# A change to a kernel

A Trainium2 kernel in raw Bass. Each change is traced through the code before it is run; then its result is given, and at the end why.

## The inputs

From the reference program:

~~~python
kernel_name = 'mk_prb_d1_jaxref_r8_406f87'
_drawn_inputs = setup_inputs
def setup_inputs(seed: int=0):
    np.random.seed(seed)
    _w = jnp.asarray
    def _L0_attn_setup():
        import jax, jax.numpy as jnp
        import numpy as np
        D_MODEL = 128
        H = 16
        BZ = 64
        key = jax.random.key(seed)
        ks = jax.random.split(key, 9)
        B, N = (4, 512)
        s = 1.0 / np.sqrt(D_MODEL)
        x = jax.random.normal(ks[0], (B, N, D_MODEL), jnp.float32)
        Wq = jax.random.normal(ks[1], (D_MODEL, D_MODEL), jnp.float32) * s
        Wk = jax.random.normal(ks[2], (D_MODEL, D_MODEL), jnp.float32) * s
        Wv = jax.random.normal(ks[3], (D_MODEL, D_MODEL), jnp.float32) * s
        Wo = jax.random.normal(ks[4], (D_MODEL, D_MODEL), jnp.float32) * s
        bq = jax.random.normal(ks[5], (D_MODEL,), jnp.float32) * 0.01
        bk = jax.random.normal(ks[6], (D_MODEL,), jnp.float32) * 0.01
        bv = jax.random.normal(ks[7], (D_MODEL,), jnp.float32) * 0.01
        bo = jax.random.normal(ks[8], (D_MODEL,), jnp.float32) * 0.01
        return {'x': x, 'Wq': Wq, 'bq': bq, 'Wk': Wk, 'bk': bk, 'Wv': Wv, 'bv': bv, 'Wo': Wo, 'bo': bo}
    _L0_attn_in = _L0_attn_setup()
    def _L0_ffn_setup():
        import jax, jax.numpy as jnp
        import numpy as np
        BS, L, D = (4, 256, 128)
        H, E, K = (8, 16, 2)
        HD = D // H
        I = 512 // H
        key = jax.random.key(seed)
        ks = jax.random.split(key, 10)
        s = lambda k, shp, fan: jax.random.normal(k, shp, jnp.float32) / np.sqrt(fan)
        return {'x': jax.random.normal(ks[0], (BS, L, D), jnp.float32), 'Wm': s(ks[1], (D, D), D), 'bm': jnp.zeros((D,), jnp.float32), 'expert_emb': jax.random.normal(ks[2], (HD, E), jnp.float32), 'W1': s(ks[3], (E, HD, I), HD), 'b1': jnp.zeros((E, I), jnp.float32), 'W2': s(ks[4], (E, I, HD), I), 'b2': jnp.zeros((E, HD), jnp.float32), 'Wo': s(ks[5], (D, D), D), 'bo': jnp.zeros((D,), jnp.float32)}
    _L0_ffn_in = _L0_ffn_setup()
    _d = {'L0_attn_x': _L0_attn_in['x'], 'L0_attn_Wq': _L0_attn_in['Wq'], 'L0_attn_bq': _L0_attn_in['bq'], 'L0_attn_Wk': _L0_attn_in['Wk'], 'L0_attn_bk': _L0_attn_in['bk'], 'L0_attn_Wv': _L0_attn_in['Wv'], 'L0_attn_bv': _L0_attn_in['bv'], 'L0_attn_Wo': _L0_attn_in['Wo'], 'L0_attn_bo': _L0_attn_in['bo'], 'L0_ffn_Wm': _L0_ffn_in['Wm'], 'L0_ffn_bm': _L0_ffn_in['bm'], 'L0_ffn_expert_emb': _L0_ffn_in['expert_emb'], 'L0_ffn_W1': _L0_ffn_in['W1'], 'L0_ffn_b1': _L0_ffn_in['b1'], 'L0_ffn_W2': _L0_ffn_in['W2'], 'L0_ffn_b2': _L0_ffn_in['b2'], 'L0_ffn_Wo': _L0_ffn_in['Wo'], 'L0_ffn_bo': _L0_ffn_in['bo']}
    _x0 = _d['L0_attn_x']
    _d['L0_attn_x'] = jax.random.normal(jax.random.fold_in(jax.random.key(seed), 1), (16, 512, 128), dtype=_x0.dtype)
    del _x0
    return _d
def setup_inputs(seed=0):
    import zlib
    import numpy as np
    out = dict(_drawn_inputs(seed))
    spreads = {'L0_ffn_bm': (0.0, 0.1),
     'L0_ffn_b1': (0.0, 0.1),
     'L0_ffn_b2': (0.0, 0.1),
     'L0_ffn_bo': (0.0, 0.1)}
    factors = {'L0_attn_bq': 38.231, 'L0_attn_bk': 64.0, 'L0_attn_bv': 5.843, 'L0_attn_bo': 6.164}
    for name, (base, spread) in spreads.items():
        noise = np.random.default_rng([zlib.crc32(name.encode()), seed]).standard_normal(out[name].shape)
        drawn = base * np.exp(spread * noise) if base else spread * noise
        out[name] = jnp.asarray(drawn.astype(out[name].dtype))
    for name, factor in factors.items():
        out[name] = (out[name] * factor).astype(out[name].dtype)
    return out
~~~

## The kernel

This version passes the check below. Parts that the changes do not touch are left out, as marked.

~~~python
from contextlib import ExitStack
import concourse.bass as bass
from concourse import mybir
F32 = mybir.dt.float32
BF16 = mybir.dt.bfloat16
U32 = mybir.dt.uint32
ALU = mybir.AluOpType
ACT = mybir.ActivationFunctionType
AX = mybir.AxisListType
B, N, D = 16, 512, 128
P = 128
NT = N // P
AH, AD = 16, 8
NG = AH // 2
BZ = 64
NBK = N // BZ
FH, FD = 8, 16
NE, HID = 16, 64
NTILE = NE * HID // P
EPS = 1e-5
SCALE = float(AD) ** -0.5
TERMS = [(0, 0), (0, 1), (0, 2), (1, 0), (1, 1), (2, 0)]
HEAD_DMAS = 2 * len(TERMS)
MXR = NG * NBK // 2
QK_ROWS = len(TERMS) * AD
HALF = 64
# ... lines 27 to 30 left out
GROUPS = FH * NTILE // 2
G_RING = 8
UNITS = [[(0, 0), (1, 128), (7, 320), (2, 512), (3, 768)], [(4, 0), (5, 256), (6, 512)]]
UNIT_WIDTH = [1024, 768]
# ... lines 35 to 40 left out
def key_range(i):
    if i == 0:
        return 0, N
# ... lines 44 to 58 stand in the diff
BEFORE_OUT_C = sum(k % 2 for gi in range(OUT_AT) for part in chunks_at(gi) for k in part)
class Count:
    def __init__(self):
        self.base, self.n = 0, 0
    def up(self, k=1):
        self.n += k
        return self.base + self.n
    @property
    def now(self):
        return self.base + self.n
def over_batches(eng, counts, prologue, body):
    prologue()
    before = [c.n for c in counts]
# ... lines 72 to 79 left out
    body(B - 2, True, False)
    body(B - 1, False, False)
def wait(eng, sem, value):
# ... lines 83 to 89 stand in the diff
        def ps(name, shape):
# ... lines 91 to 98 stand in the diff
        bo_sb = sb("bo", [P, D])
        emb_sb = sb("emb", [P, P])
        arena = sb("arena", [P, 2 * G_RING * 2 * N])
# ... lines 102 to 110 left out
        w1_st = sb("w1_st", [FFN_ROWS + 3, NE * HID], BF16)
        w2_sb = sb("w2", [P, NTILE, 32])
        b2_sb = sb("b2", [P, P])
# ... lines 114 to 120 stand in the diff
        idle = sb("idle", [P, 1])
        zero_col = sb("zero_col", [P, 1])
        stats = sb("stats", [P, NT, 6])
        mean_var = sb("mean_var", [P, NT, 2])
        var_eps = sb("var_eps", [P, NT])
        rstd = sb("rstd", [P, NT])
# ... lines 127 to 154 stand in the diff
        const_in = sem("const_in")
        made = sem("made")
        w1_split = sem("w1_split")
        w1_in = sem("w1_in")
        x_in, xr_in = sem("x_in"), sem("xr_in")
# ... lines 160 to 166 stand in the diff
        ring_full, ring_free = sem("ring_full"), sem("ring_free")
        u_full, u_free = sem("u_full"), sem("u_free")
# ... lines 169 to 176 stand in the diff
        x_rows = x.rearrange("(b t p) d -> b p t d", p=P, t=NT)
        out_rows = out.rearrange("(b t p) d -> b p t d", p=P, t=NT)
        loads = [
            (wm_sb[:, :], wm), (ident[:, :], ident_d), (wq_sb[:, :], wq), (wk_sb[:, :], wk),
            (bias3[:, 0:1], bq), (bias3[:, 1:2], bk), (bias3[:, 2:3], bm), (emb_sb[:, :], emb),
# ... lines 182 to 189 stand in the diff
        block = ctx.enter_context(nc.Block())
        @block.sync
        def _(sp):
            x_used, xr_used, c_seen, ring_seen = Count(), Count(), Count(), Count()
            q_s, k_s, t_s, g_s, m_s = Count(), Count(), Count(), Count(), Count()
            counts = [x_used, xr_used, c_seen, ring_seen, q_s, k_s, t_s, g_s, m_s]
            def load_x(b):
                wait(sp, xn_ready, x_used.now)
                x_used.up()
                sp.dma_start(xt[:, :, :], x_rows[b]).then_inc(x_in, 16)
            def restack_t():
# ... lines 201 to 207 stand in the diff
                        r = HALF * ab + AD * s
                        sp.dma_start(k_st[r:r + AD, ab, :, :],
                                     k_parts[HALF * ab:HALF * (ab + 1), part, :]).then_inc(k_in, 16)
            def restack_g():
                sp.wait_ge(g_split, g_s.up())
                for ab in range(2):
                    for part in range(3):
                        r = HALF * ab + NE * part
                        sp.dma_start(g_st[r:r + NE, :, :],
# ... lines 217 to 228 stand in the diff
                        r = HALF * ab + AD * s
                        sp.dma_start(k_dg[r:r + AD, :, N * ab:N * (ab + 1)],
                                     k_turned[HALF * ab:HALF * (ab + 1), part, :]).then_inc(kd_in, 16)
            def place_max():
                for h in range(2):
                    sp.wait_ge(m_split, m_s.up())
                    for ab in range(2):
                        for part in range(3):
                            r = HALF * ab + QK_ROWS + part
                            sp.dma_start(q_st[r:r + 1, 4 * h:4 * h + 4, :],
                                         m_parts[:, h, part, HALF * ab:HALF * (ab + 1)]).then_inc(m_in, 16)
                ring_seen.up(GROUPS + 2 * NG)
            def store(b, before):
                sp.wait_ge(c_free, c_seen.up(OUT_C + before))
                sp.dma_start(out_rows[b], y[:, :, :]).then_inc(y_out, 16)
            def prologue():
                load_x(0)
                for dst, src in loads:
                    sp.dma_start(dst, src).then_inc(const_in, 16)
                sp.wait_ge(made, N_MADE)
                for ab in range(2):
                    r = HALF * ab + QK_ROWS
                    sp.dma_start(k_dg[r:r + 3, :, N * ab:N * (ab + 1)], minus_d).then_inc(w1_in, 16)
                sp.wait_ge(w1_split, 1)
                for s, (_, part) in enumerate(TERMS):
                    sp.dma_start(w1_st[FD * s:FD * (s + 1), :], w1parts[0:FD, part, :]).then_inc(w1_in, 16)
                for part in range(3):
                    r = FFN_ROWS + part
# ... lines 257 to 263 stand in the diff
                c_seen.up(3 + CHUNK_C + 3)
            def body(b, more, more2):
                if more2:
                    load_x(b + 2)
                wait(sp, xb_ready, xr_used.now)
                xr_used.up()
# ... lines 270 to 276 stand in the diff
                store(b, BEFORE_OUT_C if more else 0)
                if more:
                    place_max()
                    c_seen.up(CHUNK_C - BEFORE_OUT_C + (3 if more2 else 0))
            over_batches(sp, counts, prologue, body)
            sp.wait_ge(y_out, 16 * B)
# ... lines 283 to 290 stand in the diff
            def power():
                pool.wait_ge(var_ready, var_s.up())
                nc.gpsimd.tensor_tensor(rstd[:, :], var_eps[:, :], minus_half[:, :], ALU.pow).then_inc(rstd_ready, 1)
            zeros = zero_col[:, :].broadcast_to([P, N])
            def split(src, parts, done):
                link(nc.gpsimd.tensor_tensor(parts[:, 0, :], src, zeros, ALU.add))
                link(nc.gpsimd.tensor_tensor(qk_tmp[:, :], src, parts[:, 0, :], ALU.subtract))
                link(nc.gpsimd.tensor_tensor(parts[:, 1, :], qk_tmp[:, :], zeros, ALU.add))
                nc.gpsimd.tensor_tensor(parts[:, 2, :], qk_tmp[:, :], parts[:, 1, :], ALU.subtract).then_inc(done, 1)
            def split_qk():
                wait(pool, q_in, q_in_s.now)
                q_in_s.up(HEAD_DMAS * 16)
                pool.wait_ge(c_free, c_s.up())
                split(q32[:, :], q_parts, q_split)
                pool.wait_ge(q_split, q_s.up())
                wait(pool, k_in, k_in_s.now)
                k_in_s.up(HEAD_DMAS * 16)
                pool.wait_ge(c_free, c_s.up())
                split(k32[:, :], k_parts, k_split)
                pool.wait_ge(k_split, k_s.up())
                wait(pool, kd_in, kd_in_s.now)
                kd_in_s.up(HEAD_DMAS * 16)
                for part in range(3):
                    ins = nc.gpsimd.tensor_tensor(
# ... lines 315 to 318 left out
            def gelu_phase(early):
                for j in range(FH):
                    pool.wait_ge(u_free, u_s.up(2))
                    nc.gpsimd.tensor_tensor(gated[:, 2 * j, :], gated[:, 2 * j, :], gated[:, 2 * j + 1, :],
                                            ALU.add).then_inc(halves_added, 1)
                    if early and j == 1:
                        power()
                c_s.up(CHUNK_C + (1 if early else 0))
            def prologue():
                nc.gpsimd.memset(zero_col[:, :], 0.0).then_inc(made, 1)
                nc.gpsimd.memset(minus_half[:, :], -0.5).then_inc(made, 1)
                nc.gpsimd.memset(q_st[:, :, :].bitcast(U32), 0).then_inc(made, 1)
                nc.gpsimd.memset(k_st[:, :, :, :].bitcast(U32), 0).then_inc(made, 1)
                nc.gpsimd.memset(k_dg[:, :, :].bitcast(U32), 0).then_inc(made, 1)
                pool.wait_ge(const_in, 16 * len(loads))
                pool.wait_ge(made, N_MADE)
                nc.gpsimd.tensor_tensor(bo_sb[:, :], bo_two[:, 0, :], bo_two[:, 1, :], ALU.add).then_inc(made, 1)
                pool.wait_ge(made, N_MADE + 1)
                power()
                c_s.up()
                split_qk()
# ... lines 340 to 348 stand in the diff
                    c_s.up(SUM_C + OUT_C)
                    u_s.up()
                    gelu_phase(more2)
            over_batches(pool, counts, prologue, body)
        @block.scalar
        def _(act):
            ring_s, l2_s, g_s, s_s, c_s, o1_s = (Count() for _ in range(6))
            counts = [ring_s, l2_s, g_s, s_s, c_s, o1_s]
            def take_xnT():
                act.wait_ge(s_full, s_s.up())
                nc.scalar.activation(xnT[:, :], s_bank[:, :], ACT.Identity).then_inc(s_free, 1)
            def gate_exp():
                act.wait_ge(s_free, s_s.up())
                nc.scalar.activation(pz[:, :], z[:, :], ACT.Exp).then_inc(pz_ready, 1)
            def take_q():
                act.wait_ge(c_full, c_s.up())
                nc.scalar.activation(q32[:, :], c_bank[:, :], ACT.Identity, bias=bq_scaled[:, :],
                                     scale=SCALE).then_inc(c_free, 1)
            def take_k():
                act.wait_ge(c_full, c_s.up())
                nc.scalar.activation(k32[:, :], c_bank[:, :], ACT.Identity, bias=bias3[:, 1:2]).then_inc(c_free, 1)
            def copy_gates(n):
                act.wait_ge(g_full, g_s.up())
                if n >= 2:
                    act.wait_ge(u_free, l2_s.now + n - 1)
                nc.scalar.activation(gates[:, n % 2, :], g_bank[:, :], ACT.Identity).then_inc(g_free, 1)
# ... lines 375 to 381 stand in the diff
                            act.wait_ge(u_full, l2_s.now + (gi - G_RING) // 2 + 1)
                        nc.scalar.activation(hid[:, gi % G_RING, :, :], ring[:, gi % 2, :, :],
# ... lines 384 to 391 stand in the diff
                    if early and gi == K_AT:
                        take_k()
                l2_s.up(2 * FH)
# ... lines 395 to 406 left out
            def body(b, more, more2):
                for g in range(NG):
                    for n in range(2):
                        act.wait_ge(ring_full, ring_s.up())
                        at = n * UNIT_WIDTH[0]
                        src = ring[:, n, :, :].rearrange("p a n -> p (a n)")[:, 0:UNIT_WIDTH[n]]
# ... lines 413 to 425 left out
        def _(dve):
            step = Count()
            x_s, r_s, sf, cf, uf, gf, pz_s = (Count() for _ in range(7))
            m_s, t_s, g_s, t_in_s, g_in_s, m_in_s, xb_s, y_s, comb_s, v_s, o_s = (Count() for _ in range(11))
            counts = [step, x_s, r_s, sf, cf, uf, gf, pz_s, m_s, t_s, g_s, t_in_s, g_in_s, m_in_s, xb_s, y_s,
                      comb_s, v_s, o_s]
            def link(ins):
                ins.then_inc(dve_done, 1)
                dve.wait_ge(dve_done, step.up())
# ... lines 435 to 475 left out
            def route():
# ... lines 477 to 492 left out
                nc.vector.tensor_tensor(by_expert(c1), by_expert(z2), per_head(5), ALU.mult).then_inc(gate_ready, 1)
            def take_gates():
                dve.wait_ge(s_full, sf.up())
                nc.vector.tensor_copy(gT32[:, :], s_bank[:, :]).then_inc(s_free, 1)
                dve.wait_ge(s_free, sf.now)
                wait(dve, g_in, g_in_s.now)
                g_in_s.up(16 * 6)
                split(gT32[:, :], g_parts, dve_tmp[:, :], g_split)
# ... lines 501 to 512 stand in the diff
                dve.wait_ge(full, cnt.up())
                for i, col, n, width in REDUCES[c]:
                    at = g % 4 * NBK + i
# ... lines 516 to 518 left out
                ins.then_inc(free, 1)
            def take_mT(h):
                rows = slice(0, MXR)
                dve.wait_ge(s_full, sf.up())
                nc.vector.tensor_copy(mT32[:, :], s_bank[rows, 0:P]).then_inc(s_free, 1)
                dve.wait_ge(s_free, sf.now)
                wait(dve, m_in, m_in_s.now)
                m_in_s.up(16 * 6)
                split(mT32[:, :], m_parts[:, h, :, :], m_tmp[:, :], m_split)
                dve.wait_ge(m_split, m_s.up())
            def gate_half(n):
                dve.wait_ge(g_free, gf.up())
                dve.wait_ge(u_full, uf.up())
                nc.vector.tensor_tensor(gated[:, n, :], u_bank[:, :], gates[:, n % 2, :], ALU.mult).then_inc(u_free, 1)
            def take_comb():
                dve.wait_ge(c_full, cf.up())
                nc.vector.tensor_copy(combT[:, :], c_bank[:, :]).then_inc(c_free, 1)
            def take_o(grp):
                bank, full, free = ((u_bank, u_full, u_free), (g_bank, g_full, g_free))[grp]
                dve.wait_ge(full, uf.up() if grp == 0 else gf.now)
                nc.vector.tensor_copy(o_sb[:, grp, :], bank[:, :]).then_inc(free, 1)
# ... lines 540 to 566 stand in the diff
                        norm_stats()
                    if early and gi == NORM_AT:
                        normalise()
                    if early and gi == TURN_AT:
                        sf.up()
# ... lines 572 to 580 stand in the diff
                        take_mT(MAX_AT.index(gi))
                    if early and gi == T_AT:
                        take_t()
                if early:
                    take_logits()
            def prologue():
                nc.vector.memset(t_st[:, :, :], 1.0).then_inc(made, 1)
                nc.vector.memset(g_st[:, :, :].bitcast(U32), 0).then_inc(made, 1)
                nc.vector.memset(v_dg[:, :, :, :], 0.0).then_inc(made, 1)
                nc.vector.memset(mx[0][:, :], 0.0)
                nc.vector.memset(mx[1][:, :], 0.0)
                dve.wait_ge(made, N_MADE)
                for ab in range(2):
                    rows = slice(HALF * ab, HALF * (ab + 1))
# ... lines 595 to 608 left out
            def body(b, more, more2):
                if more:
                    split_t()
# ... lines 612 to 637 stand in the diff
            def turn_xn():
                pe.wait_ge(xn_ready, xn_s.up())
                claim(s_free, s_uses)
# ... lines 641 to 644 left out
            def project_t():
                pe.wait_ge(s_free, xnT_at[0])
                project(wm_sb, c_bank, c_free, c_uses, c_full)
                t_at[0] = c_uses.now
            def project(weight, bank, free, uses, full):
                claim(free, uses)
                mm(bank[:, :], weight[:, :], xnT[:, :], start=True, stop=True).then_inc(full, 1)
            def logits():
                pe.wait_ge(c_free, t_at[0])
# ... lines 654 to 657 left out
            def turn_gates():
                pe.wait_ge(gate_ready, gate_s.up())
                claim(s_free, s_uses)
                for j in range(NT):
                    ins = nc.tensor.transpose(s_bank[:, j * P:(j + 1) * P], c1[:, j * P:(j + 1) * P], ident[:, :])
                ins.then_inc(s_full, 1)
            def values():
                claim(s_free, s_uses)
                for m in range(NBK):
                    for ab in range(2):
                        ins = mm(s_bank[HALF * ab:HALF * (ab + 1), m * HALF:(m + 1) * HALF],
                                 xnT[:, m * BZ:(m + 1) * BZ], wv_sb[:, HALF * ab:HALF * (ab + 1)], start=True, stop=True)
                ins.then_inc(s_full, 1)
            def score_chunk(g, c):
                bank, full, free, uses = ((s_bank, s_full, s_free, s_uses), (c_bank, c_full, c_free, c_uses))[c % 2]
                claim(free, uses)
                for i, col in CHUNKS[c]:
# ... lines 675 to 681 stand in the diff
                claim(s_free, s_uses)
                nc.tensor.transpose(s_bank[:, 0:P], mx[h][:, :], ident[:, :]).then_inc(s_full, 1)
            def hidden(gi):
                h = HEAD_ORDER[gi // 4]
                for a in range(2):
# ... lines 687 to 701 stand in the diff
            def combine():
                pe.wait_ge(halves_added, added_s.up(FH))
                claim(c_free, c_uses)
# ... lines 705 to 709 left out
                ins.then_inc(c_full, 1)
            def shifted(g, n):
                for m, col in UNITS[n]:
                    for lo, width in query_runs(m):
                        bank, c0 = col // N, col % N
# ... lines 715 to 718 left out
            def attend(grp, ms):
                if 0 in ms:
                    claim((u_free, g_free)[grp], (u_uses, g_uses)[grp])
                bank = (u_bank, g_bank)[grp]
                for m in ms:
                    for lo, width in query_runs(m):
                        n = next(k for k in range(2) if m in [a for a, _ in UNITS[k]])
                        col = dict(UNITS[n])[m] + n * UNIT_WIDTH[0]
                        off = 0 if lo == 0 else BZ
                        for q in range(4):
                            ins = mm(bank[32 * q:32 * (q + 1), lo:lo + width], v_dg[:, m, 4 * grp + q, :],
                                     prob_half[grp][:, q, col + off:col + off + width],
# ... lines 731 to 753 stand in the diff
                        if gi < 2:
                            if with_out:
                                pe.wait_ge(prob_ready, prob_s.now + gi - 1)
                        else:
# ... lines 758 to 786 stand in the diff
                        turn_max(MAX_AT.index(gi))
                    if early and gi == T_AT:
                        project_t()
# ... lines 790 to 796 left out
            def prologue():
                pe.wait_ge(const_in, 16 * len(loads))
                pe.wait_ge(made, N_MADE)
# ... lines 800 to 802 left out
                project(wq_sb, c_bank, c_free, c_uses, c_full)
                project(wk_sb, c_bank, c_free, c_uses, c_full)
                turn_gates()
# ... lines 806 to 811 stand in the diff
                        pe.wait_ge(m_in, m_s.up(16 * 6))
                    for n in range(2):
                        if g == 0:
                            pe.wait_ge(hid_ready, hid_s.now + n - 1)
                        else:
                            pe.wait_ge(prob_ready, prob_s.now + 2 * g + n - 1)
                        shifted(g, n)
                    if g == 1:
                        combine()
                    if g >= 4:
# ... lines 822 to 836 stand in the diff
    import ml_dtypes as _ml
    import numpy as _np
    import concourse.bacc as _bacc
# ... lines 840 to 842 left out
    f32 = _np.float32
    def pair_cols(w):
# ... lines 845 to 852 stand in the diff
    b2 = _np.zeros((2, NE, FH // 2, FH // 2, 2, FD), f32)
    for hp in range(FH // 2):
        for ab in range(2):
# ... lines 856 to 863 left out
    for ab in range(2):
        for part in range(3):
            for e in range(NE):
                gate_spread[ab, NE * part + e, ab, e // 8, e % 8, :] = 1
    head_sum = _np.zeros((NE // 2, FD, 2, 2, FD), f32)
# ... lines 869 to 886 stand in the diff
    nc = _bacc.Bacc("TRN2", target_bir_lowering=False, num_devices=1)
    feed, args = {}, []
# ... lines 889 to 896 left out
~~~

## The check

Each version is built for the chip and then run in the instruction-level simulator with its race detector on. The run must end, and the outputs must be finite and agree with the reference within bounds. A version can fail by a data race, a semaphore race, a deadlock, NaN or inf, wrong values, a read of memory that it has not written, or a refusal by the build. The simulator fills memory that was never written with NaN and refuses most reads of bytes that still belong to an earlier tile.

## Change 1, to the kernel above

~~~diff
--- before.py
+++ after.py
@@ -44,15 +44,16 @@
     return BZ * (i - 1), BZ * min(i + 2, NBK)
 CHUNKS = [[(0, 0)], [(1, 0), (2, 192), (7, 384)], [(3, 0), (4, 192)], [(5, 0), (6, 192)]]
 REDUCES = [[(0, 0, 1, 512)], [(1, 0, 2, 192), (7, 384, 1, 128)], [(3, 0, 2, 192)], [(5, 0, 2, 192)]]
-FIRST_CHUNK = 6
-MAX_AT = (19, GROUPS - 1)
-LAG = 5
-OUT_AT = 8
+FIRST_CHUNK = 5
+MAX_AT = (18, GROUPS - 2)
+SECOND_AT = [5 + 28 * n // 15 for n in range(2 * FH)]
+TURN_O_AT, TURN_BACK_AT, OUT_AT = 5, 7, 9
 STATS_AT, NORM_AT = 12, 17
-TURN_AT = GROUPS - 2
-T_AT, Q_AT, K_AT = GROUPS, GROUPS + 2, GROUPS + 3
+TURN_AT = GROUPS - 3
+T_AT, Q_AT, K_AT = GROUPS - 1, GROUPS, GROUPS + 1
+STEPS = GROUPS + 2
 OUT_S, CHUNK_S, GATES_S = 1, 2 * NG + 2, 1
-OUT_C, CHUNK_C, SUM_C = 2, 2 * NG, 1
+OUT_C, CHUNK_C, SUM_C = 3, 2 * NG, 1
 def chunks_at(gi):
     here = [k for k in range(4 * NG) if FIRST_CHUNK + 3 * k // 4 == gi]
     return here[:1], here[1:]
@@ -83,7 +84,7 @@
     if not (isinstance(value, int) and value <= 0):
         eng.wait_ge(sem, value)
 def program(nc, x, wq, bq, wk, bk, wv, bv, wo_a, wm, bm, emb, w1b1, w2, b2, wo_f, bo_a, bo_f,
-            ident_d, gate_spread_d, head_sum_d, den_spread_d, rank_d, minus_d, out):
+            ident_d, gate_spread_d, head_sum_d, rank_d, minus_d, out):
     with ExitStack() as ctx:
         def sb(name, shape, dt=F32):
             return ctx.enter_context(nc.sbuf_tensor(name, shape, dt))
@@ -91,8 +92,7 @@
             return ctx.enter_context(nc.psum_tensor(name, shape, F32))
         def sem(name):
             return ctx.enter_context(nc.semaphore(name))
-        wq_sb, wk_sb, wv_sb, wm_sb, wof_sb = (sb(n, [P, D]) for n in ("wq", "wk", "wv", "wm", "wof"))
-        woa_sb = sb("woa", [P, 2, D])
+        wq_sb, wk_sb, wv_sb, wm_sb, woa_sb, wof_sb = (sb(n, [P, D]) for n in ("wq", "wk", "wv", "wm", "woa", "wof"))
         bias3 = sb("bias3", [P, 3])
         bq_scaled = sb("bq_scaled", [P, 1])
         bv_sb = sb("bv", [P, D])
@@ -114,7 +114,6 @@
         ident = sb("ident", [P, P])
         gate_spread = sb("gate_spread", [P, 4, P], BF16)
         head_sum = sb("head_sum", [P, 2, 32])
-        den_spread = sb("den_spread", [P, P])
         rank = sb("rank", [P, NT * FH * NE])
         minus_half = sb("minus_half", [P, NT])
         xt = sb("xt", [P, NT, D])
@@ -127,28 +126,32 @@
         xn = sb("xn", [P, NT, D])
         xnT = sb("xnT", [P, N])
         q32, k32, t32, gT32 = (sb(n, [P, N]) for n in ("q32", "k32", "t32", "gT32"))
-        qk_tmp, dve_tmp = sb("qk_tmp", [P, N]), sb("dve_tmp", [P, N])
+        qk_tmp = sb("qk_tmp", [P, N])
         q_parts, k_parts, t_parts, g_parts = (sb(n, [P, 3, N], BF16) for n in
                                               ("q_parts", "k_parts", "t_parts", "g_parts"))
         k_turned = sb("k_turned", [P, 3, N], BF16)
         rt = [P, NT * FH * NE]
-        z, pz, c1, one1, z2, one2 = (sb(n, rt) for n in ("z", "pz", "c1", "one1", "z2", "one2"))
+        z, pz, c1, z2 = (sb(n, rt) for n in ("z", "pz", "c1", "z2"))
+        gates = sb("gates", [P, 2, N])
+        one1, one2 = gates[:, 0, :], gates[:, 1, :]
+        dve_tmp = z2
         top = sb("top", [P, 8, NT * FH])
         t_st = sb("t_st", [FFN_ROWS + 3, FH, N], BF16)
         g_st = sb("g_st", [P, FH // 2, N], BF16)
         q_st = sb("q_st", [P, NG, N], BF16)
+        q_ch = sb("q_ch", [P, NG, N], BF16)
         k_st = sb("k_st", [P, 2, NG, N], BF16)
         k_dg = sb("k_dg", [P, NG, 2 * N], BF16)
         v_dg = sb("v_dg", [P, NBK, NG, 32])
-        gates = sb("gates", [P, 2, N])
         mx = [sb(f"mx{h}", [P, P]) for h in range(2)]
         mT32, m_tmp = sb("mT32", [MXR, P]), sb("m_tmp", [MXR, P])
         m_parts = sb("m_parts", [MXR, 2, 3, P], BF16)
         combT = sb("combT", [P, N])
         o_sb = sb("o_sb", [P, 2, N])
-        rden = sb("rden", [P, 2, N])
+        rden = sb("rden", [P, 2, NT * 8])
+        o_tok = sb("o_tok", [P, NT, D])
+        oT = sb("oT", [P, N])
         xr = sb("xr", [P, NT, D])
-        xb = sb("xb", [P, NT, D])
         y = sb("y", [P, NT, D])
         ring = ps("ring", [P, 2, 2, N])
         u_bank, g_bank, s_bank, c_bank = (ps(n, [P, N]) for n in ("u_bank", "g_bank", "s_bank", "c_bank"))
@@ -160,7 +163,7 @@
         var_ready, rstd_ready, xn_ready = sem("var_ready"), sem("rstd_ready"), sem("xn_ready")
         q_split, k_split = sem("q_split"), sem("k_split")
         t_split, g_split, m_split = sem("t_split"), sem("g_split"), sem("m_split")
-        t_in, g_in, q_in, k_in, m_in = (sem(n) for n in ("t_in", "g_in", "q_in", "k_in", "m_in"))
+        t_in, g_in, q_in, qc_in, k_in, m_in = (sem(n) for n in ("t_in", "g_in", "q_in", "qc_in", "k_in", "m_in"))
         pz_ready = sem("pz_ready")
         gate_ready = sem("gate_ready")
         v_ready = sem("v_ready")
@@ -169,8 +172,7 @@
         g_full, g_free = sem("g_full"), sem("g_free")
         s_full, s_free = sem("s_full"), sem("s_free")
         c_full, c_free = sem("c_full"), sem("c_free")
-        hid_ready, gated_ready, prob_ready = sem("hid_ready"), sem("gated_ready"), sem("prob_ready")
-        comb_ready, o_ready, on_ready = sem("comb_ready"), sem("o_ready"), sem("on_ready")
+        hid_ready, prob_ready = sem("hid_ready"), sem("prob_ready")
         k_turn, kd_in, halves_added = sem("k_turn"), sem("kd_in"), sem("halves_added")
         xb_ready, y_out = sem("xb_ready"), sem("y_out")
         dve_done, act_done, pool_done = sem("dve_done"), sem("act_done"), sem("pool_done")
@@ -182,8 +184,8 @@
             (w1raw[:, :], w1b1), (rank[:, :], rank_d.broadcast_to([P, NT * FH * NE])),
             (wv_sb[:, :], wv), (bv_sb[:, :], bv.broadcast_to([P, D])),
             (w2_sb[:, :, :], w2), (b2_sb[:, :], b2), (gate_spread[:, :, :], gate_spread_d),
-            (head_sum[:, :, :], head_sum_d), (den_spread[:, :], den_spread_d),
-            (wof_sb[:, :], wo_f), (woa_sb[:, :, :], wo_a),
+            (head_sum[:, :, :], head_sum_d),
+            (wof_sb[:, :], wo_f), (woa_sb[:, :], wo_a),
             (bo_two[:, 0, :], bo_a.broadcast_to([P, D])), (bo_two[:, 1, :], bo_f.broadcast_to([P, D])),
         ]
         N_MADE = 8
@@ -201,7 +203,15 @@
                 sp.wait_ge(t_split, t_s.up())
                 for s, (part, _) in enumerate(TERMS):
                     sp.dma_start(t_st[FD * s:FD * (s + 1), :, :], t_parts[:, part, :]).then_inc(t_in, 16)
-            def restack_k():
+            def stack_q(stacked, done):
+                for ab in range(2):
+                    for s, (part, _) in enumerate(TERMS):
+                        r = HALF * ab + AD * s
+                        sp.dma_start(stacked[r:r + AD, :, :],
+                                     q_parts[HALF * ab:HALF * (ab + 1), part, :]).then_inc(done, 16)
+            def restack_chunks():
+                sp.wait_ge(q_split, q_s.up())
+                stack_q(q_ch, qc_in)
                 sp.wait_ge(k_split, k_s.up())
                 for ab in range(2):
                     for s, (_, part) in enumerate(TERMS):
@@ -217,12 +227,7 @@
                                      g_parts[HALF * ab:HALF * (ab + 1), part, :]).then_inc(g_in, 16)
             def restack_q():
                 wait(sp, ring_full, ring_seen.now)
-                sp.wait_ge(q_split, q_s.up())
-                for ab in range(2):
-                    for s, (part, _) in enumerate(TERMS):
-                        r = HALF * ab + AD * s
-                        sp.dma_start(q_st[r:r + AD, :, :],
-                                     q_parts[HALF * ab:HALF * (ab + 1), part, :]).then_inc(q_in, 16)
+                stack_q(q_st, q_in)
                 sp.wait_ge(k_turn, k_s.now)
                 for ab in range(2):
                     for s, (_, part) in enumerate(TERMS):
@@ -257,7 +262,7 @@
                     sp.dma_start(w1_st[r:r + 1, :], w1parts[FD:FD + 1, part, :]).then_inc(w1_in, 16)
                 load_x(1)
                 restack_t()
-                restack_k()
+                restack_chunks()
                 restack_g()
                 restack_q()
                 place_max()
@@ -270,7 +275,7 @@
                 sp.dma_start(xr[:, :, :], x_rows[b]).then_inc(xr_in, 16)
                 if more:
                     restack_t()
-                    restack_k()
+                    restack_chunks()
                     restack_g()
                     restack_q()
                 c_seen.up(SUM_C)
@@ -283,8 +288,8 @@
         @block.gpsimd
         def _(pool):
             step = Count()
-            var_s, q_s, k_s, xr_s, q_in_s, k_in_s, c_s, kd_in_s, u_s = (Count() for _ in range(9))
-            counts = [step, var_s, q_s, k_s, xr_s, q_in_s, k_in_s, c_s, kd_in_s, u_s]
+            var_s, q_s, k_s, xr_s, q_in_s, k_in_s, c_s, kd_in_s, u_s, y_s = (Count() for _ in range(10))
+            counts = [step, var_s, q_s, k_s, xr_s, q_in_s, k_in_s, c_s, kd_in_s, u_s, y_s]
             def link(ins):
                 ins.then_inc(pool_done, 1)
                 pool.wait_ge(pool_done, step.up())
@@ -340,9 +345,10 @@
                 gelu_phase(True)
             def body(b, more, more2):
                 pool.wait_ge(xr_in, xr_s.up(16))
-                pool.wait_ge(c_free, c_s.now)
+                wait(pool, y_out, y_s.now)
+                y_s.up(16)
                 for j in range(NT):
-                    ins = nc.gpsimd.tensor_tensor(xb[:, j, :], xr[:, j, :], bo_sb[:, :], ALU.add)
+                    ins = nc.gpsimd.tensor_tensor(y[:, j, :], xr[:, j, :], bo_sb[:, :], ALU.add)
                 ins.then_inc(xb_ready, 1)
                 if more:
                     split_qk()
@@ -375,7 +381,7 @@
             def gelu_phase(early):
                 s_s.up(CHUNK_S)
                 c_s.up(CHUNK_C)
-                for gi in range(GROUPS + LAG):
+                for gi in range(STEPS):
                     if gi < GROUPS:
                         act.wait_ge(ring_full, ring_s.up())
                         if gi >= G_RING and gi % 2 == 0:
@@ -384,8 +390,8 @@
                                              ACT.Gelu).then_inc(hid_ready, 1)
                     if early and gi == TURN_AT:
                         take_xnT()
-                    if gi >= LAG and (gi - LAG) % 2 == 0:
-                        copy_gates((gi - LAG) // 2)
+                    if gi + 1 in SECOND_AT:
+                        copy_gates(SECOND_AT.index(gi + 1))
                     if early and gi == Q_AT:
                         c_s.up()
                         take_q()
@@ -501,12 +507,12 @@
                 dve.wait_ge(g_split, g_s.up())
             def take_v():
                 dve.wait_ge(s_full, sf.up())
-                for m in range(NBK):
-                    for ab in range(2):
-                        rows = slice(HALF * ab, HALF * (ab + 1))
-                        src = s_bank[rows, m * HALF:(m + 1) * HALF].rearrange("p (g d) -> p g d", d=AD)
-                        bias = bv_sb[rows, HALF * ab:HALF * (ab + 1)].rearrange("p (g d) -> p g d", d=AD)
-                        ins = nc.vector.tensor_tensor(v_dg[rows, m, :, 16 * ab:16 * ab + AD], src, bias, ALU.add)
+                for ab in range(2):
+                    rows = slice(HALF * ab, HALF * (ab + 1))
+                    src = s_bank[rows, :].rearrange("p (m g d) -> p m g d", m=NBK, d=AD)
+                    bias = bv_sb[rows, HALF * ab:HALF * (ab + 1)].rearrange("p (g d) -> p g d", d=AD)
+                    ins = nc.vector.tensor_tensor(v_dg[rows, :, :, 16 * ab:16 * ab + AD], src,
+                                                  bias.unsqueeze(1).broadcast_to([HALF, NBK, NG, AD]), ALU.add)
                 ins.then_inc(s_free, 1)
             def take_max(g, c):
                 bank, full, free, cnt = ((s_bank, s_full, s_free, sf), (c_bank, c_full, c_free, cf))[c % 2]
@@ -540,27 +546,32 @@
             def normalise_o(grp):
                 bank, full, free, cnt = ((c_bank, c_full, c_free, cf), (s_bank, s_full, s_free, sf))[grp]
                 dve.wait_ge(full, cnt.up())
-                nc.vector.reciprocal(rden[:, grp, :], bank[:, :]).then_inc(free, 1)
-                dve.wait_ge(free, cnt.now)
-                nc.vector.tensor_tensor(o_sb[:, grp, :], o_sb[:, grp, :], rden[:, grp, :], ALU.mult).then_inc(on_ready, 1)
+                heads = bank[:, :].rearrange("p (j k r) -> p j k r", j=NT, r=16)
+                recip = rden[:, grp, :].rearrange("p (j k) -> p j k", j=NT)
+                link(nc.vector.reciprocal(recip, heads[:, :, :, AD]))
+                nc.vector.tensor_tensor(o_tok[:, :, HALF * grp:HALF * (grp + 1)].rearrange("p j (k d) -> p j k d", d=AD),
+                                        heads[:, :, :, 0:AD], recip.unsqueeze(3).broadcast_to([P, NT, 8, AD]),
+                                        ALU.mult).then_inc(free, 1)
+            def take_oT():
+                dve.wait_ge(c_full, cf.up())
+                nc.vector.tensor_copy(oT[:, :], c_bank[:, :]).then_inc(c_free, 1)
             def finish():
                 dve.wait_ge(xb_ready, xb_s.up())
-                wait(dve, y_out, y_s.now)
-                y_s.up(16)
                 dve.wait_ge(c_full, cf.up())
-                nc.vector.tensor_tensor(y[:, :, :].rearrange("p t d -> p (t d)"), c_bank[:, :],
-                                        xb[:, :, :].rearrange("p t d -> p (t d)"), ALU.add).then_inc(c_free, 1)
+                row = y[:, :, :].rearrange("p t d -> p (t d)")
+                nc.vector.tensor_tensor(row, c_bank[:, :], row, ALU.add).then_inc(c_free, 1)
             def gelu_phase(with_out, early):
-                half = 0
-                for gi in range(GROUPS + LAG):
+                for gi in range(STEPS):
                     if with_out and gi == 0:
                         normalise_o(0)
-                    if gi == 4:
+                    if gi == 3:
                         if with_out:
                             take_o(1)
                         take_v()
-                        if with_out:
-                            normalise_o(1)
+                    if with_out and gi == TURN_O_AT:
+                        normalise_o(1)
+                    if with_out and gi == TURN_BACK_AT:
+                        take_oT()
                     if with_out and gi == OUT_AT:
                         finish()
                     if early and gi == STATS_AT:
@@ -572,9 +583,8 @@
                     first, rest = chunks_at(gi)
                     for chunk in first:
                         take_max(chunk // 4, chunk % 4)
-                    if gi >= LAG and (gi - LAG) % 2 == 0:
-                        gate_half(half)
-                        half += 1
+                    if gi in SECOND_AT:
+                        gate_half(SECOND_AT.index(gi))
                     for chunk in rest:
                         take_max(chunk // 4, chunk % 4)
                     if gi in MAX_AT:
@@ -612,26 +622,28 @@
                     route()
                     cf.up(2)
                 take_comb()
+                if more:
+                    take_gates()
                 take_o(0)
                 if more:
-                    take_gates()
                     gf.up()
                     gelu_phase(True, more2)
                 else:
                     gf.up()
+                    normalise_o(0)
                     take_o(1)
-                    normalise_o(0)
                     normalise_o(1)
+                    take_oT()
                     finish()
             over_batches(dve, counts, prologue, body)
         @block.tensor
         def _(pe):
             mm = nc.tensor.matmul
-            xnT_at, t_at = [None], [None]
+            xnT_at, t_at, o1_at = [None], [None], [None]
             xn_s, s_uses, c_uses, u_uses, g_uses, ring_uses = (Count() for _ in range(6))
-            gate_s, hid_s, prob_s, added_s, t_in_s, g_in_s, q_s, k_s, m_s, kd_s, on_s = (Count() for _ in range(11))
+            gate_s, hid_s, prob_s, added_s, t_in_s, g_in_s, q_s, qc_s, k_s, m_s, kd_s = (Count() for _ in range(11))
             counts = [xn_s, s_uses, c_uses, u_uses, g_uses, ring_uses, gate_s, hid_s, prob_s, added_s, t_in_s, g_in_s,
-                      q_s, k_s, m_s, kd_s, on_s]
+                      q_s, qc_s, k_s, m_s, kd_s]
             def claim(free, uses):
                 wait(pe, free, uses.now)
                 uses.up()
@@ -675,7 +687,7 @@
                     lo, hi = key_range(i)
                     for ab in range(2):
                         ins = mm(bank[HALF * ab:HALF * (ab + 1), col:col + hi - lo],
-                                 q_st[:, g, i * BZ:(i + 1) * BZ], k_st[:, ab, g, lo:hi], start=True, stop=True)
+                                 q_ch[:, g, i * BZ:(i + 1) * BZ], k_st[:, ab, g, lo:hi], start=True, stop=True)
                 ins.then_inc(full, 1)
             def turn_max(h):
                 pe.wait_ge(c_free, c_uses.now)
@@ -687,15 +699,16 @@
                     t = 2 * (gi % 4) + a
                     ins = mm(ring[:, gi % 2, a, :], w1_st[:, t * P:(t + 1) * P], t_st[:, h, :], start=True, stop=True)
                 ins.then_inc(ring_full, 1)
-            def second(n):
+            def spread_gates(n):
                 h, u = HEAD_ORDER[n // 2], n % 2
                 claim(g_free, g_uses)
                 mm(g_bank[:, :], gate_spread[0:HALF + GATE_ROWS, 2 * (h % 2) + u, :], g_st[0:HALF + GATE_ROWS, h // 2, :],
                    start=True, stop=True).then_inc(g_full, 1)
+            def second(n):
                 claim(u_free, u_uses)
                 pe.wait_ge(hid_ready, hid_s.now + 2 * (n + 1))
                 for a in range(4):
-                    t = 4 * u + a
+                    t = 4 * (n % 2) + a
                     slot = (2 * n + a // 2) % G_RING
                     ins = mm(u_bank[32 * a:32 * (a + 1), :], w2_sb[:, t, :], hid[:, slot, a % 2, :], start=True, stop=True)
                 ins.then_inc(u_full, 1)
@@ -731,23 +744,30 @@
                                      start=(m == 0), stop=(m == NBK - 1), skip_group_check=True)
                 if NBK - 1 in ms:
                     ins.then_inc((u_full, g_full)[grp], 1)
-            def spread_den(grp):
+            def turn_o(grp):
                 bank, full, free, uses = ((c_bank, c_full, c_free, c_uses), (s_bank, s_full, s_free, s_uses))[grp]
                 claim(free, uses)
                 pe.wait_ge((u_free, g_free)[grp], (u_uses, g_uses)[grp].now)
-                mm(bank[:, :], den_spread[:, :], o_sb[:, grp, :], start=True, stop=True).then_inc(full, 1)
+                for j in range(NT):
+                    ins = nc.tensor.transpose(bank[:, j * P:(j + 1) * P], o_sb[:, grp, j * P:(j + 1) * P], ident[:, :])
+                ins.then_inc(full, 1)
+                if grp == 1:
+                    o1_at[0] = s_uses.now
+            def turn_back():
+                pe.wait_ge(s_free, o1_at[0])
+                claim(c_free, c_uses)
+                for j in range(NT):
+                    ins = nc.tensor.transpose(c_bank[:, j * P:(j + 1) * P], o_tok[:, j, :], ident[:, :])
+                ins.then_inc(c_full, 1)
             def project_out():
                 claim(c_free, c_uses)
-                pe.wait_ge(on_ready, on_s.up(2))
                 for j in range(NT):
                     tok = slice(j * P, (j + 1) * P)
                     mm(c_bank[:, tok], combT[:, tok], wof_sb[:, :], start=True, stop=False)
-                    for grp in range(2):
-                        ins = mm(c_bank[:, tok], o_sb[:, grp, tok], woa_sb[:, grp, :], start=False, stop=(grp == 1))
+                    ins = mm(c_bank[:, tok], oT[:, tok], woa_sb[:, :], start=False, stop=True)
                 ins.then_inc(c_full, 1)
             def gelu_phase(with_out, early):
-                half = 0
-                for gi in range(GROUPS + LAG):
+                for gi in range(STEPS):
                     if gi < GROUPS:
                         if gi == 0:
                             pe.wait_ge(t_in, t_in_s.up(16 * len(TERMS)))
@@ -758,29 +778,33 @@
                             pe.wait_ge(hid_ready, hid_s.now + gi - 1)
                         hidden(gi)
                     if with_out:
-                        if gi < 4:
-                            attend(1, [2 * gi, 2 * gi + 1])
-                            if gi == 0:
-                                spread_den(0)
+                        if gi < 2:
+                            attend(1, range(4 * gi, 4 * gi + 4))
+                        if gi == 0:
+                            turn_o(0)
+                    if gi == 3:
+                        values()
+                    if with_out:
+                        if gi == TURN_O_AT:
+                            turn_o(1)
+                        if gi == TURN_BACK_AT:
+                            turn_back()
                         if gi == OUT_AT:
                             project_out()
-                    if gi == 4:
-                        values()
-                        if with_out:
-                            spread_den(1)
-                    if gi == LAG:
+                    if gi == SECOND_AT[0] - 1:
                         pe.wait_ge(g_in, g_in_s.up(16 * 6))
                     if gi == FIRST_CHUNK:
+                        pe.wait_ge(qc_in, qc_s.up(16 * HEAD_DMAS))
                         pe.wait_ge(k_in, k_s.up(16 * HEAD_DMAS))
-                        pe.wait_ge(q_in, q_s.up(16 * HEAD_DMAS))
                     if early and gi == TURN_AT:
                         turn_xn()
                     first, rest = chunks_at(gi)
                     for chunk in first:
                         score_chunk(chunk // 4, chunk % 4)
-                    if gi >= LAG and (gi - LAG) % 2 == 0:
-                        second(half)
-                        half += 1
+                    if gi in SECOND_AT:
+                        second(SECOND_AT.index(gi))
+                    if gi + 1 in SECOND_AT:
+                        spread_gates(SECOND_AT.index(gi + 1))
                     for chunk in rest:
                         score_chunk(chunk // 4, chunk % 4)
                     if gi in MAX_AT:
@@ -806,6 +830,7 @@
                 pe.wait_ge(w1_in, 16 * 11)
                 gelu_phase(False, True)
             def body(b, more, more2):
+                pe.wait_ge(q_in, q_s.up(16 * HEAD_DMAS))
                 pe.wait_ge(kd_in, kd_s.up(16 * HEAD_DMAS))
                 for g in range(NG):
                     if g % 4 == 0:
@@ -822,15 +847,17 @@
                         if g == 4:
                             pe.wait_ge(prob_ready, prob_s.now + 8)
                         attend(0, [2 * (g - 4), 2 * (g - 4) + 1])
+                    if more and g == 6:
+                        turn_gates()
                 prob_s.up(2 * NG)
                 if more:
-                    turn_gates()
                     gelu_phase(True, more2)
                 else:
                     pe.wait_ge(prob_ready, prob_s.now)
                     attend(1, range(NBK))
-                    spread_den(0)
-                    spread_den(1)
+                    turn_o(0)
+                    turn_o(1)
+                    turn_back()
                     project_out()
             over_batches(pe, counts, prologue, body)
 def kernel(**inputs):
@@ -845,8 +872,6 @@
         return w.reshape(-1, NG, 2, AD).transpose(0, 2, 3, 1).reshape(-1, D)
     wv = a["L0_attn_Wv"].reshape(D, NG, 2, AD).transpose(0, 2, 1, 3).reshape(D, D)
     bv = a["L0_attn_bv"].reshape(NG, 2, AD).transpose(1, 0, 2).reshape(1, D)
-    wo_a = _np.zeros((4, 2, 16, 2, D), f32)
-    wo_a[:, :, :AD] = a["L0_attn_Wo"].reshape(2, 4, 2, AD, D).transpose(1, 2, 3, 0, 4)
     wm = a["L0_ffn_Wm"].reshape(D, FH, FD).transpose(0, 2, 1).reshape(D, D)
     bm = a["L0_ffn_bm"].reshape(FH, FD).T.reshape(D, 1)
     emb = _np.zeros((FD, FH // 2, 2, 2, NE, FH // 2), f32)
@@ -869,18 +894,15 @@
     for o in range(FD):
         for ab in range(2):
             head_sum[:, o, ab, ab, o] = 1
-    den_spread = _np.zeros((8, 16, 8, 16), f32)
-    for k in range(8):
-        den_spread[k, AD, k, :] = 1
     arrays = {
         "x": a["L0_attn_x"].reshape(B * N, D),
         "wq": pair_cols(a["L0_attn_Wq"]), "bq": pair_cols(a["L0_attn_bq"]).reshape(D, 1),
         "wk": pair_cols(a["L0_attn_Wk"]), "bk": pair_cols(a["L0_attn_bk"]).reshape(D, 1),
-        "wv": wv, "bv": bv, "wo_a": wo_a.reshape(P, 2, D), "wm": wm, "bm": bm,
+        "wv": wv, "bv": bv, "wo_a": a["L0_attn_Wo"], "wm": wm, "bm": bm,
         "emb": emb.reshape(P, P), "w1b1": w1b1, "w2": w2.reshape(P, NTILE, 32), "b2": b2.reshape(P, P),
         "wo_f": a["L0_ffn_Wo"], "bo_a": a["L0_attn_bo"].reshape(1, D), "bo_f": a["L0_ffn_bo"].reshape(1, D),
         "ident": _np.eye(P, dtype=f32), "gate_spread": gate_spread.reshape(P, 4, P),
-        "head_sum": head_sum.reshape(P, 2, 32), "den_spread": den_spread.reshape(P, P),
+        "head_sum": head_sum.reshape(P, 2, 32),
         "rank": _np.tile(_np.repeat(_np.arange(NE, 0, -1, dtype=f32), FH // 2), 2 * NT).reshape(1, NT * FH * NE),
         "minus": _np.full((3, NG * N), -1, _ml.bfloat16),
     }
~~~

### Trace

1. Hunks in order.
- Constants: FIRST_CHUNK, MAX_AT, SECOND_AT, TURN_O_AT, TURN_BACK_AT, OUT_AT, TURN_AT, T/Q/K_AT, STEPS, and OUT_C 2→3.
- Signature: den_spread_d is dropped. `woa_sb` becomes [P, D], and the den_spread tile goes.
- Tiles: `dve_tmp = z2`; one1/one2 become views of `gates`; new `q_ch`, `o_tok`, `oT`; small `rden`; no `xb`.
- Semaphores: new qc_in; gated_ready, comb_ready, o_ready and on_ready go.
- SP: `stack_q`, with `restack_chunks` filling q_ch and `restack_q` filling q_st.
- Pool: adds xr and bo into `y` behind y_out.
- ACT: copy_gates at SECOND_AT minus 1.
- DVE: merged take_v, token-layout normalise_o, take_oT, finish in place, and take_gates before take_o(0).
- PE: q_ch in score_chunk, spread_gates apart from second, turn_o, turn_back, turn_gates at g == 6.
- Host: wo_a in plain layout.

2. Space. q_ch adds 8*512*2 = 8192 bytes per partition, and o_tok and oT add 2048 each: 12288. Removed: dve_tmp 2048, one1/one2 4096, half of woa 512, den_spread 512, xb 2048, and rden from 4096 to 256 (3840), in all 13056. The total falls by 768 bytes.

3. Schedule. GROUPS = 8*8//2 = 32 and STEPS = 34. SECOND_AT = 5,6,8,10,12,14,16,18,19,21,23,25,27,29,31,33. second(n) waits for 2(n+1) hid_ready: n=0 at step 5 needs 2, n=8 at 19 needs 18, and n=15 at 33 needs 32. Each group has been issued by then. ACT at gi=8 needs u_full from second(0) (step 5); at gi=24 from second(8) (step 19); at gi=30 from second(11) (step 25). No cycle forms here.

4. Chunks. Step = 5 + 3k//4: k=0,1 at 5, k=3 at 7, k=15 at 16, k=31 at 28. Maxima are turned at 18 and 30, after their chunks. turn_xn at 29 lies between them: values, 16 even chunks and one maximum make 18 = CHUNK_S before it. That count agrees. BEFORE_OUT_C counts odd k below step 9, namely 1, 3 and 5, giving 3.

5. c_bank with output: turn_o(0) at 0, chunk 1 at 5, turn_back at 7 before chunk 3, project_out at 9. DVE takes them in the order normalise_o(0), take_max, take_oT, take_max, finish. The three output uses equal OUT_C = 3.

6. s_bank: values at 3, turn_o(1) at 5, then chunk 0. DVE has take_v, normalise_o(1), take_max. `pe.wait_ge(s_free, o1_at[0])` ensures that o_tok's second half is written before turn_back, and the c_free claim covers the first half.

7. Can the gates alias collide? ACT's copy_gates(0) needs g_full. That needs spread_gates(0) behind g_in, hence g_split, hence take_gates after turn_gates' `pe.wait_ge(gate_ready, ...)`, which the last line of route raises. So route's use of one1/one2 is over. In the other direction, gate_half(15) has waited for g_free, which covers ACT's write, and DVE's own `link` wait in take_logits comes between its read and the next route. For z2, take_gates' split comes after gate_ready; whether take_logits leaves a live value in z2 across split_t depends on left-out lines.

8. turn_gates at g == 6 precedes attend(0, [4, 5])'s successor at g == 7 on PE, and DVE runs take_comb, take_gates, take_o(0). gate_ready comes from route, earlier on DVE, so this is not a deadlock.

9. y: Pool waits y_out for 16*b before batch b's write, so store b−1 has landed. finish waits xb_ready. That replaces the removed c_free wait, since store b−1 itself waited for that batch's finish.

10. Layout: transposed columns are (k=8, r=16) with denominator r=8. o_tok column 64*grp + 8*(2q+ab) + d is head 2(4grp+q)+ab, the original order, so plain Wo matches. The operands have three free dims, and only one tensor input comes from PSUM, which the Trainium skill's PSUM page allows for VectorE. take_v keeps src column 64m+8g+d and stays legal.

11. q_ch: who writes all its bytes? `stack_q(q_ch, qc_in)` writes `stacked[r:r + AD, :, :]` with `r = HALF * ab + AD * s`, AD = 8, s = 0..5. For ab=0 that is rows 0–47; for ab=1, rows 64–111. TERMS has six entries, so 12 DMAs match HEAD_DMAS, and the wait on 16*12 closes their ordering. Rows 48–63 and 112–127 are not among them.

12. Is there an initial clear? Pool's prologue memsets `q_st[:, :, :].bitcast(U32)`, k_st and k_dg, along with zero_col and minus_half: five increments. DVE adds t_st, g_st and v_dg: three. That is N_MADE = 8, with nothing for q_ch. The name is new in this diff, so no unchanged left-out line can name it. place_max writes maximum rows 48–50 and 112–114 into q_st only. The 32 rows of q_ch stay unwritten for every batch.

13. Does the reader touch them? score_chunk uses `q_ch[:, g, i * BZ:(i + 1) * BZ]` as the stationary operand against `k_st[:, ab, g, lo:hi]`, all 128 partitions. The k_st rows there are zero from the memset. In the passing version q_st's padding was zeroed too; now it is NaN fill, and NaN times 0 is NaN. The contraction runs over all partitions, so every output element of s_bank is NaN.

14. First arrival: prologue, gelu_phase(False, True), gi = 5, chunk 0 (g=0, i=0), after qc_in and k_in. No branch skips it. take_max reads s_bank, mx[0] carries the result, turn_max and m_parts pass it on, and place_max puts it in the bias rows of q_st, so the scores and outputs are also affected.

15. Weighing: the aliases, moved banks and counts hold where printed. The unwritten q_ch rows are certain on every schedule and are met in the prologue. Their origin is a read of unwritten SBUF, but raw tensors have no earlier-tile owner to refuse, so the fill should show itself as NaN in the first score matmul. The forecast is NaN on the way, with an unwritten-read report as the nearest alternative.

Verdict before the run: it produces NaN or inf (chance of passing: 3 in 100).

### Result

The version read memory that it had not written, or went out of bounds.

~~~text
RuntimeError: Attempt to read data for sbuf tensor q_ch (id: 54) accessed memory that's partially uninitialized
~~~

## Trying a fix

Steps 11 and 12 found it: `stack_q(q_ch, qc_in)` leaves 32 rows unwritten, hence the message's "partially uninitialized" for `q_ch`. Its id 54 is only the tensor's number. A clear counted in `made` supplies those rows before SP restacks and PE reads.

~~~diff
--- before.py
+++ after.py
@@ -189,5 +189,5 @@
             (bo_two[:, 0, :], bo_a.broadcast_to([P, D])), (bo_two[:, 1, :], bo_f.broadcast_to([P, D])),
         ]
-        N_MADE = 8
+        N_MADE = 9
         block = ctx.enter_context(nc.Block())
         @block.sync
@@ -334,4 +334,5 @@
                 nc.gpsimd.memset(minus_half[:, :], -0.5).then_inc(made, 1)
                 nc.gpsimd.memset(q_st[:, :, :].bitcast(U32), 0).then_inc(made, 1)
+                nc.gpsimd.memset(q_ch[:, :, :].bitcast(U32), 0).then_inc(made, 1)
                 nc.gpsimd.memset(k_st[:, :, :, :].bitcast(U32), 0).then_inc(made, 1)
                 nc.gpsimd.memset(k_dg[:, :, :].bitcast(U32), 0).then_inc(made, 1)
~~~

The clear covers all 128 rows, and later DMAs replace only rows 0–47 and 64–111, so padding stays zero. Nine `made` increments match `N_MADE`; SP, Pool, DVE and PE waits use that name, and no space is added. The remaining risk is a second fault after the first score matmul, likely in aliases that left-out lines use, or a fixed count there. A pass is more likely than not. Chance of passing: 77 in 100.

The patched version passed the check.

The run confirms that clearing `q_ch` and counting it in `made` suffices here; it was not run on a chip. The patch cures the fault and gives up no part of the change, at the price of one more clear in the prologue. DVE's prologue, beside the `g_st` clear, could hold it as well. The forecast's "likely in aliases that left-out lines use" was a guess; the run showed no such fault.

## Why change 1 failed

The rule comes from the check: a plain matmul's read of SBUF that was never written is refused, and the matmul in `score_chunk` takes its stationary operand over all partitions, padding included. Before the change `score_chunk` read `q_st`, whose padding was protected by `nc.gpsimd.memset(q_st[:, :, :].bitcast(U32), 0)`.

On a chip (not run) the matching `k_st` rows are zero, so finite leftovers add nothing, but a NaN or inf pattern would poison the scores. Harm is possible, not settled.

The trace in hindsight. The forecast missed the outcome but reached the cause: it expected NaN, and the run stopped at the read. Steps 11 and 12 decided it, and their row counts hold.

Step 15 is false where it says "no earlier-tile owner to refuse, so the fill should show itself as NaN". The simulator tracks written bytes of raw tensors and refused first. The NaN results that steps 13 and 14 follow from the matmul onward were therefore never reached.

Step 5 is false in a detail: "take_max, take_oT, take_max, finish" has one reduction between `take_oT` and `finish`, but odd chunks 3 and 5 both fall there (at gi 7 and 8).

Step 7 left its `z2` question to left-out lines. The failing run settled only `q_ch`; the pass of the patched version supports the remaining orders in the simulator. `split_qk` there has no wait on `qc_in`: the DMAs that read `q_parts` for `q_ch` are ordered before the next split through PE's `qc_in` wait, the later projection of q (its place in PE's `gelu_phase` is in left-out lines), `take_q` and Pool's `c_free` wait.

To carry over. When an operand is split into a second stacked buffer, compare the rows its DMAs fill with the rows the matmul reads. Where the matmul reads more, check that something else writes those rows, ordered before the read; here that is a memset counted in `made`. Under this check, an unwritten read by a plain matmul like the one in `score_chunk` is refused before any NaN appears.
